# A change to a kernel

A Trainium2 kernel in raw Bass. Each change is traced through the code before it is run; then its result is given, and at the end why.

## The inputs

From the reference program:

~~~python
kernel_name = 'mk_sandwich_d1_jaxref_r4_e9ebc0'
_drawn_inputs = setup_inputs
def setup_inputs(seed: int=0):
    np.random.seed(seed)
    _w = jnp.asarray
    def _L0_attn_setup():
        import jax, jax.numpy as jnp
        import numpy as np
        B, S, HIDDEN = (2, 512, 1024)
        TP = 2
        PART = HIDDEN // TP
        NUM_HEADS = 16 // TP
        HEAD_DIM = PART // NUM_HEADS
        MASKED_BIAS = -10000.0
        key = jax.random.key(seed)
        k_x, k_wq, k_bq, k_wo, k_bo = jax.random.split(key, 5)
        x = jax.random.normal(k_x, (B, S, HIDDEN), dtype=jnp.float32)
        w_qkv = jax.random.normal(k_wq, (3 * PART, HIDDEN), dtype=jnp.float32) * 0.02
        b_qkv = jax.random.normal(k_bq, (3 * PART,), dtype=jnp.float32) * 0.02
        w_o = jax.random.normal(k_wo, (HIDDEN, PART), dtype=jnp.float32) * 0.02
        b_o = jax.random.normal(k_bo, (HIDDEN,), dtype=jnp.float32) * 0.02
        return {'x': x, 'w_qkv': w_qkv, 'b_qkv': b_qkv, 'w_o': w_o, 'b_o': b_o}
    _L0_attn_in = _L0_attn_setup()
    def _L0_ffn_setup():
        import jax, jax.numpy as jnp
        import numpy as np
        RANKS = (8, 16, 32, 64)
        TOPK = 1
        SCALING = 1.0 / 4
        key = jax.random.key(seed)
        ks = jax.random.split(key, 7)
        D_IN, D_OUT, MAX_R, N_RANKS = (1024, 1024, 64, len(RANKS))
        B_, S_ = (4, 512)
        return {'hidden_states': jax.random.normal(ks[0], (B_, S_, D_IN), jnp.float32), 'W': jax.random.normal(ks[1], (D_OUT, D_IN), jnp.float32) * 0.02, 'b': jax.random.normal(ks[2], (D_OUT,), jnp.float32) * 0.02, 'A': jax.random.normal(ks[3], (MAX_R, D_IN), jnp.float32) * 0.02, 'B': jnp.zeros((D_OUT, MAX_R), jnp.float32) + jax.random.normal(ks[4], (D_OUT, MAX_R), jnp.float32) * 0.02, 'gate_w': jax.random.normal(ks[5], (N_RANKS, D_IN), jnp.float32) * 0.02, 'gate_b': jax.random.normal(ks[6], (N_RANKS,), jnp.float32) * 0.02}
    _L0_ffn_in = _L0_ffn_setup()
    _d = {'L0_attn_x': _L0_attn_in['x'], 'L0_attn_w_qkv': _L0_attn_in['w_qkv'], 'L0_attn_b_qkv': _L0_attn_in['b_qkv'], 'L0_attn_w_o': _L0_attn_in['w_o'], 'L0_attn_b_o': _L0_attn_in['b_o'], 'L0_ffn_W': _L0_ffn_in['W'], 'L0_ffn_b': _L0_ffn_in['b'], 'L0_ffn_A': _L0_ffn_in['A'], 'L0_ffn_B': _L0_ffn_in['B'], 'L0_ffn_gate_w': _L0_ffn_in['gate_w'], 'L0_ffn_gate_b': _L0_ffn_in['gate_b']}
    _x0 = _d['L0_attn_x']
    _d['L0_attn_x'] = jax.random.normal(jax.random.fold_in(jax.random.key(seed), 1), (8, 512, 1024), dtype=_x0.dtype)
    del _x0
    return _d
def setup_inputs(seed=0):
    import zlib
    import numpy as np
    out = dict(_drawn_inputs(seed))
    spreads = {}
    factors = {'L0_ffn_b': 3.238, 'L0_ffn_gate_b': 22.242}
    for name, (base, spread) in spreads.items():
        noise = np.random.default_rng([zlib.crc32(name.encode()), seed]).standard_normal(out[name].shape)
        drawn = base * np.exp(spread * noise) if base else spread * noise
        out[name] = jnp.asarray(drawn.astype(out[name].dtype))
    for name, factor in factors.items():
        out[name] = (out[name] * factor).astype(out[name].dtype)
    return out
~~~

## The kernel

This version passes the check below. Parts that the changes do not touch are left out, as marked.

~~~python
from collections import namedtuple
from contextlib import ExitStack
import concourse.bass as bass
from concourse import mybir
ALU = mybir.AluOpType
ACT = mybir.ActivationFunctionType
AX = mybir.AxisListType
F32 = mybir.dt.float32
F32R = mybir.dt.float32r
U32 = mybir.dt.uint32
# ... lines 11 to 17 stand in the diff
            return ctx.enter_context(nc.sbuf_tensor(name, shape, dt))
# ... lines 19 to 23 left out
class Output:
    AHEAD = 4
    def __init__(self, nc, ctx, whole, S, D, PART, R, NAG):
        def sb(name, shape, dt, c=ctx):
            return c.enter_context(nc.sbuf_tensor(name, shape, dt))
        def sem(name):
            return whole.enter_context(nc.semaphore(name))
        KD, KV = D // P, PART // P
        self.R, self.KV = R, KV
# ... lines 33 to 96 left out
def attention_phase(nc, whole, x, wqkvT, bqk, bv, valsT, wl_late, vals_stored, ps_o, C, W, woT, bo, wagT, BT, gb):
    NB, S, D = x.shape
    E = wqkvT.shape[1]
    PART = E // 3
    HD = 64
    NH = PART // HD
    NPAIR = NH // 2
    KD = D // P
    NT = S // P
    assert NT == 4 and NH == 8 and S == 512
    PT_OFF = [0, 512, 896, 1152]
    PT_N = 1280
# ... lines 109 to 115 stand in the diff
        ([("v", 2, 0, WHOLE)], [("v", 3, 0, WHOLE)]),
# ... lines 117 to 141 left out
    with ExitStack() as ctx:
        def sb(name, shape, dt, c=ctx):
            return c.enter_context(nc.sbuf_tensor(name, shape, dt))
        def sem(name):
            return whole.enter_context(nc.semaphore(name))
# ... lines 147 to 161 left out
        with ExitStack() as early:
# ... lines 163 to 168 stand in the diff
        masked = sb("masked", [P, 1], F32)
        cnt = sb("cnt", [P, 4], F32)
        bqk_s = sb("bqk_s", [P, 2 * NPAIR], F32)
        bv_s = sb("bv_s", [HD, NH], F32)
        stats = sb("stats", [P, NT, 12], F32)
        mv = sb("mv", [P, NT, 2], F32)
        var_eps = sb("var_eps", [P, NT], F32)
        rstd = sb("rstd", [P, NT], F32)
        nmean = sb("nmean", [P, NT], F32)
        shift0 = sb("shift0", [P, 1], F32)
        mone = sb("mone", [P, 1], F32)
        hold = sb("hold", [1, 15], F32)
        nm = sb("nm", [P, 2, 4], F32)
        acc = sb("acc", [P, 2, 4], F32)
        wm = sb("wm", [P, 2, 4], F32)
# ... lines 184 to 190 stand in the diff
        ps_v = ctx.enter_context(nc.psum_tensor("ps_v", [P, 512], F32))
        x_landed = [sem(f"x_landed{i}") for i in range(NT)]
# ... lines 193 to 202 left out
        xn_ready = sem("xn_ready")
# ... lines 204 to 210 stand in the diff
        x_full = sem("x_full")
# ... lines 212 to 223 left out
        q_low = sem("q_low")
# ... lines 225 to 230 stand in the diff
        mask_done = sem("mask_done")
        max_done = sem("max_done")
        nm_ready = sem("nm_ready")
        exp_done = sem("exp_done")
        cw_done = sem("cw_done")
        den_ready = sem("den_ready")
        rden_ready = sem("rden_ready")
        wn_done = sem("wn_done")
        d_ready = sem("d_ready")
        p_ready = sem("p_ready")
        pv_done = sem("pv_done")
        vlo_done = sem("vlo_done")
        vals_ready = sem("vals_ready")
# ... lines 244 to 261 stand in the diff
        W_CHUNKS = [[k] for k in range(KD)] + [[k, k + 1] for k in range(0, KD, 2)]
# ... lines 263 to 406 left out
        def gpsimd(pool):
            def layernorm(t, b):
                n, q = 4 * b + t, t
                pool.wait_ge(mv_ready, n + 1)
                pool.tensor_tensor(var_eps[:, q:q + 1], mv[:, q, 1:2], eps[:, :], ALU.add).then_inc(ve_done, 1)
# ... lines 412 to 414 left out
                pool.drain()
                if isinstance(b, int) and n == 0:
                    pool.tensor_tensor(shift0[:, :], nmean[:, q:q + 1], rstd[:, q:q + 1], ALU.mult).then_inc(x0_shift, 1)
                    return
                at = x_tile(t, b)
                pool.tensor_scalar(at, at, nmean[:, q:q + 1], rstd[:, q:q + 1], ALU.add, ALU.mult)\
                    .then_inc(xn_ready, 1)
            def denominator(h, b):
                H, q = 8 * b + h, h % 2
                pool.wait_ge(exp_done, H + 1)
                pool.tensor_tensor(cw[:, q, :], wm[:, q, :], cnt[:, :], ALU.mult).then_inc(cw_done, 1)
                pool.wait_ge(cw_done, H + 1)
                pool.tensor_tensor(den[:, q, :], cw[:, q, :], acc[:, q, :], ALU.add).then_inc(den_ready, 1)
            def weights(h, b):
                H, q = 8 * b + h, h % 2
                pool.wait_ge(rden_ready, H + 1)
# ... lines 431 to 446 stand in the diff
                    if g == 0 or t == 1:
                        pool.wait_ge(x_hi_act, 6 * b + 4 * g + t - 5)
                    else:
                        pool.wait_ge(q_full, 4 * b)
                        pool.wait_ge(x_raw, 8 * b - 6 + 2 * t)
                        pool.tensor_tensor(hold[:, 1 + t:2 + t], mone[0:1, :], mone[0:1, :], ALU.mult)
                        pool.tensor_scalar(x_place(xTh, t, g), x_turned(t, b, g), 1.0, 1.0, ALU.mult, ALU.mult)\
                            .then_inc(x_hi_pool, 1)
                        pool.wait_ge(x_hi_pool, 2 * b + t - 3)
                    pool.tensor_tensor(x_place(xTl, t, g), x_turned(t, b, g), x_place(xTh, t, g).bitcast(F32),
                                       ALU.subtract).then_inc(x_lo_pool, 1)
# ... lines 458 to 470 left out
            def next_low(n):
                _, _, raw_place, hi, lo = W.chunks[n]
                pool.wait_ge(next_hi, n + 1)
                pool.tensor_tensor(lo, raw_place, hi.bitcast(F32), ALU.subtract).then_inc(next_lo_pool, 1)
            def tile_scale(c, row, n):
                pool.wait_ge(W.mv_ready[c], n + 1)
                pool.tensor_tensor(W.var_eps[row], W.mv[row][:, 1:2], eps[:, :], ALU.add)
                pool.drain()
                pool.tensor_tensor(W.rstd[row], W.var_eps[row], mhalf[:, :], ALU.pow)
                pool.drain()
# ... lines 481 to 488 left out
            def last_body(b):
                turns = ((W.z_done, 2), (W.zf_done, 2), (W.out_done, 2), (W.x2_full, 2), (W.x1_done, 2),
                         (W.out_stored[0], 16), (W.out_stored[1], 16), (W.f_done, 3))
                for at, (done, turn) in enumerate(turns):
                    pool.memset(hold[:, 5 + at:6 + at], 0.0).then_inc(done, turn)
# ... lines 494 to 521 left out
            for i in range(NT):
                pool.memset(cnt[:, i:i + 1], float(S - (i + 1) * P)).then_inc(consts, 1)
# ... lines 524 to 530 stand in the diff
            pool.wait_ge(consts, 13)
# ... lines 532 to 535 left out
            for t in range(NT):
                layernorm(t, 0)
            pool.wait_ge(w_hi, 1)
            pool.tensor_tensor(wl_chunk(0), raw_chunk(0), wh_chunk(0).bitcast(F32), ALU.subtract).then_inc(w0_lo, 1)
# ... lines 540 to 542 left out
        def vector(dve):
            def layernorm_stats(t, b):
# ... lines 545 to 550 left out
                dve.drain()
                dve.bn_aggr(mv[:, q, :], stats[:, q, :]).then_inc(mv_ready, 1)
            def x0_low(t):
                for g in range(2):
                    dve.wait_ge(x0_hi, 2 * t + g + 1)
                    dve.tensor_tensor(x_place(xTl, t, g), x0_bank(t, g)[:, :].rearrange("p (k t) -> p k t", k=4),
                                      x_place(xTh, t, g).bitcast(F32), ALU.subtract).then_inc(x_lo_dve, 1)
# ... lines 558 to 560 left out
            def x_low(g, b):
                for t in ((2, 3) if g == 0 else (0,)):
                    dve.wait_ge(x_hi_act, 6 * b + 4 * g + t - 5)
                    dve.tensor_tensor(x_place(xTl, t, g), x_turned(t, b, g), x_place(xTh, t, g).bitcast(F32),
                                      ALU.subtract).then_inc(x_lo_dve, 1)
            def p_lo(h, g, b):
                n = PT_GROUP[g][1] // P
                dve.wait_ge(t_hi, 3 * (8 * b + h) + g + 1)
                dve.tensor_tensor(LOW_GROUPS[g].rearrange("p (n c) -> p n c", n=n),
                                  ps_t[g % 2][:, 0:n * P].rearrange("p (n c) -> p n c", n=n),
                                  HIGH_GROUPS[g].bitcast(F32), ALU.subtract).then_inc(t_lo, 1)
# ... lines 572 to 579 left out
            def k_lo(p, b):
                dve.wait_ge(k_high, 4 * b + p + 1)
                for s in range(2):
                    own = slice(0, HD) if s == 0 else slice(HD, P)
                    last = dve.scalar_tensor_tensor(
                        out=kst[p % 2][own, s, 1, :], in0=k_bank(p, b)[own, :],
                        scalar=bqk_s[own, NPAIR + p:NPAIR + p + 1],
# ... lines 587 to 595 stand in the diff
                dve.wait_ge(s_done, H + 1)
                dve.memset(hold[:, 0:1], 0.0).then_inc(held, 1)
                m = maskf[:, :].bitcast(U32)
                diag = ps_s[:, 384:1536].rearrange("p (i c) -> p i c", c=384)[:, :, 0:P]
                dve.copy_predicated(diag, m.unsqueeze(1).to_broadcast([P, 3, P]),
                                    masked[:, :].unsqueeze(1).to_broadcast([P, 3, P])).then_inc(mask_done, 1)
                dve.copy_predicated(ps_s[:, 896:1024], m, masked[:, :].to_broadcast([P, P])).then_inc(mask_done, 1)
# ... lines 603 to 609 left out
            def reciprocal(h, b):
                dve.wait_ge(den_ready, 8 * b + h + 1)
                dve.reciprocal(rden[:, h % 2, :], den[:, h % 2, :]).then_inc(rden_ready, 1)
            def vals_sum(h, b):
# ... lines 614 to 616 left out
                dve.scalar_tensor_tensor(out=vt[0:HD, :], in0=ps_v[0:HD, :], scalar=bv_s[:, h:h + 1],
                                         in1=vt[HD:P, :], op0=ALU.add, op1=ALU.add).then_inc(vals_ready, 1)
            def next_low(n):
                _, _, raw_place, hi, lo = W.chunks[n]
                dve.wait_ge(next_hi, n + 1)
                dve.tensor_tensor(lo, raw_place, hi.bitcast(F32), ALU.subtract).then_inc(next_lo, 1)
            def tile_vals_low(n):
                dve.wait_ge(W.v_hi, n + 1)
                dve.tensor_tensor(W.vl[:, n % 2, :, :], W.vraw[:, n % 2, :, :], W.vh[:, n % 2, :, :].bitcast(F32),
                                  ALU.subtract).then_inc(W.v_ready, 1)
            def tile_out(n, half, statistics=True):
# ... lines 628 to 631 left out
                dve.tensor_tensor(W.y[n][:, cols], ps_j[half][:, :], W.bo_s[:, cols], ALU.add).then_inc(W.y_done, 1)
                if not statistics:
                    return
                dve.drain()
                dve.bn_stats(W.stats[0][:, 6 * half:6 * half + 6], W.y[n][:, cols])
                if half == 1:
                    dve.drain()
                    dve.bn_aggr(W.mv[n], W.stats[0]).then_inc(W.mv_ready[0], 1)
            def tile_statistics(n):
# ... lines 641 to 643 left out
                dve.drain()
                dve.bn_aggr(W.mv[4], W.stats[1]).then_inc(W.mv_ready[1], 1)
            def product_statistics(n):
                for half in range(2):
                    dve.bn_stats(W.stats[0][:, 6 * half:6 * half + 6], W.y[n][:, PART * half:PART * half + PART])
                dve.drain()
                dve.bn_aggr(W.mv[n], W.stats[0]).then_inc(W.mv_ready[0], 1)
            def tile_low():
                for g in range(2):
                    dve.wait_ge(W.x2_hi, g + 1)
                    dve.tensor_tensor(W.x2Tl[0][:, 4 * g:4 * g + 4, :],
                                      ps_s[:, 512 * g:512 * g + 512].rearrange("p (k t) -> p k t", k=4),
                                      W.x2Th[0][:, 4 * g:4 * g + 4, :].bitcast(F32), ALU.subtract).then_inc(W.x2_lo, 1)
            def lows(h, part, b):
                for kind, p, row, ks in between(BETWEEN, h, part, b):
                    if ks is not FIRST:
                        {"q": q_lo, "k": k_lo, "v": v_lo}[kind](p, row)
            def body(b):
# ... lines 662 to 667 stand in the diff
                        x_low(0, b + 1)
# ... lines 669 to 692 left out
                    if h not in SOON:
# ... lines 694 to 699 stand in the diff
                        x_low(1, b + 1)
            def last_body(b):
# ... lines 702 to 707 left out
                p_lo(0, 0, b)
# ... lines 709 to 716 stand in the diff
                reciprocal(2, b)
# ... lines 718 to 799 left out
        def scalar(act):
# ... lines 801 to 810 left out
            def x_back(t, g, b):
                act.wait_ge(x_full, 8 * b - 7 + 2 * t + g)
                act.activation(x_half(t, b, g), x_bank(t, g)[:, :], ACT.Copy).then_inc(x_raw, 1)
            def x_high(g, b):
# ... lines 815 to 818 left out
                for t in range(4 if g == 0 else 2):
                    act.wait_ge(x_raw, 8 * b - 7 + 2 * t + g)
                    act.activation(x_place(xTh, t, g), x_turned(t, b, g), ACT.Copy).then_inc(x_hi_act, 1)
            def p_hi(h, g, b):
                n = PT_GROUP[g][1] // P
# ... lines 824 to 833 stand in the diff
                    own = slice(0, HD) if s == 0 else slice(HD, P)
# ... lines 835 to 837 left out
            def k_hi(p, b):
                act.wait_ge(k_full, 4 * b + p + 1)
                for s in range(2):
                    own = slice(0, HD) if s == 0 else slice(HD, P)
                    last = act.activation(kst[p % 2][own, s, 0, :], k_bank(p, b)[own, :], ACT.Identity,
                                          bias=bqk_s[own, NPAIR + p:NPAIR + p + 1])
# ... lines 844 to 849 stand in the diff
                H, q = 8 * b + h, h % 2
                act.wait_ge(nm_ready, H + 1)
                act.activation(wm[:, q, 0:3], nm[:, q, 0:3], ACT.Exp, bias=masked[:, :])
                for i in range(NT):
                    n = (i + 1) * P
                    last = act.activation(pr[:, q, S_OFF[i]:S_OFF[i] + n], ps_s[:, S_OFF[i]:S_OFF[i] + n], ACT.Exp,
                                          bias=nm[:, q, i:i + 1], accum_out=acc[:, q, i:i + 1])
# ... lines 857 to 863 stand in the diff
                what, _, raw_place, hi, _ = W.chunks[n]
                act.wait_ge(next_landed[n], 32 if what == "B" else 16)
                act.activation(hi, raw_place, ACT.Copy).then_inc(next_hi, 1)
            def tile_vals_high(n):
# ... lines 868 to 870 left out
                act.activation(W.vh[:, n % 2, :, :], W.vraw[:, n % 2, :, :], ACT.Copy).then_inc(W.v_hi, 1)
            def tile_norm(out_, in_, c, row, done, n=0):
# ... lines 873 to 875 left out
                for half in range(2):
                    cols = slice(PART * half, PART * half + PART)
                    act.activation(out_[:, cols], in_[:, cols], ACT.Identity, scale=W.rstd[row], bias=W.shift[row])\
                        .then_inc(done, 1)
# ... lines 880 to 885 left out
            def highs(h, part, b):
                for kind, p, row, ks in between(BETWEEN, h, part, b):
                    if ks is not FIRST:
                        {"q": q_hi, "k": k_hi, "v": v_hi}[kind](p, row)
            def backs(h, place, b):
                for t, g in turned(h, place):
# ... lines 892 to 899 stand in the diff
# ... lines 900 to 903 left out
                    if h < NH and h not in LATE_EXPS:
# ... lines 905 to 926 left out
# ... lines 927 to 932 stand in the diff
# ... lines 933 to 937 left out
# ... lines 938 to 945 stand in the diff
# ... lines 946 to 948 left out
# ... lines 949 to 955 stand in the diff
# ... lines 956 to 959 left out
# ... lines 960 to 966 stand in the diff
                p_hi(3, 1, b)
# ... lines 968 to 974 stand in the diff
# ... lines 975 to 977 left out
# ... lines 978 to 984 stand in the diff
                vals_lo_part(4, b)
                tile_vals_high(3)
# ... lines 987 to 993 stand in the diff
                p_hi(6, 0, b)
# ... lines 995 to 1001 stand in the diff
                p_hi(7, 0, b)
# ... lines 1003 to 1009 stand in the diff
                tile_vals_high(4)
            def split_w(n):
                act.wait_ge(w_landed[n % RAW], 16 * (n // RAW + 1))
                act.activation(wh_chunk(n), raw_chunk(n), ACT.Copy).then_inc(w_hi, 1)
# ... lines 1014 to 1029 left out
            with act.Fori(0, NB - 1) as b:
                body(b)
            last_body(NB - 1)
        def last_low(dve):
            _, _, raw_place, hi, lo = W.chunks[W.B]
            dve.wait_ge(next_hi, W.B + 1)
            dve.tensor_tensor(lo, raw_place, hi.bitcast(F32), ALU.subtract).then_inc(next_lo, 1)
# ... lines 1037 to 1066 stand in the diff
                if o <= at < o + n:
                    last = pe.transpose(ps_t[g % 2][:, at - o:at - o + P],
                                        pr[:, h % 2, S_OFF[i] + j * P:S_OFF[i] + (j + 1) * P], ident[:, :])
# ... lines 1070 to 1077 stand in the diff
            def transpose_x0(t):
# ... lines 1079 to 1089 left out
            def transpose_x(t, g, b):
                pe.wait_ge(xn_ready, 4 * b + t + 1)
                if (t, g) == (0, 0):
                    pe.wait_ge(v_low, 4 * b)
# ... lines 1094 to 1105 left out
            def bank_free(kind, p, b, last):
                if kind == "k":
                    if p == 3 and not last:
                        pe.wait_ge(x_raw, 8 * b + 4)
                    elif p == 2:
                        pe.wait_ge(v_low, 4 * b + 3)
# ... lines 1112 to 1121 left out
            def project(kind, p, b, ks, last=False):
                ps = (k_bank if kind == "k" else q_bank)(p, b)
                first = isinstance(b, int) and b == 0 and p < 2
# ... lines 1125 to 1127 left out
                if (kind, p) == ("k", 0) and not first:
# ... lines 1129 to 1132 left out
                    for w, xT in ((wh, xTh), (wl, xTh), (wh, xTl)):
# ... lines 1134 to 1136 left out
                        for k in ks:
                            done = pe.matmul(ps[:, :], w[:, k, c:c + P], xT[:, k, :],
                                             start=(k == 0 and w is wh and xT is xTh),
                                             stop=(k == KD - 1 and xT is xTl), skip_group_check=True)
                else:
                    for k in ks:
                        for w, xT in ((wh, xTh), (wh, xTl), (wl, xTh)):
                            done = pe.matmul(ps[:, :], w[:, k, c:c + P], xT[:, k, :],
                                             start=(k == 0 and w is wh and xT is xTh), stop=(k == KD - 1 and w is wl),
                                             skip_group_check=True)
# ... lines 1147 to 1150 left out
            def chunk(k, w, xT, first=0, last=S):
                for kind, ps in (("k", ps_j[0]), ("q", ps_j[1])):
                    c = (kind == "k") * PART
                    done = pe.matmul(ps[:, first:last], w[:, k, c:c + P], xT[:, k, first:last],
# ... lines 1155 to 1158 left out
            def project_v(t, b, ks):
# ... lines 1160 to 1168 left out
                for k in ks:
                    w_high = wh_v[:, k, :]
                    for xT, w in ((xTh, w_high), (xTh, wl_values(k)), (xTl, w_high)):
                        done = pe.matmul(ps_j[t % 2][:, :], xT[:, k, t * P:(t + 1) * P], w,
# ... lines 1173 to 1191 left out
            def tile_product(n, half, ks):
                if ks[0] == 0:
                    pe.wait_ge(W.v_ready, n + 1)
                    if n == 0:
                        pe.wait_ge(next_lo, W.KV - 1)
                        pe.wait_ge((k_low, q_low)[half], 4 * NB)
                    else:
                        pe.wait_ge(W.y_done, 2 * n - 1 + half)
                for k in ks:
                    if (n, half, k) == (0, 0, W.KV - 1):
                        pe.wait_ge(next_lo, W.KV)
                    for a, w in ((W.vh, W.woh), (W.vh, W.wol), (W.vl, W.woh)):
                        done = pe.matmul(ps_j[half][:, :], a[:, n % 2, k, :], w[:, k, PART * half:PART * half + PART],
                                         start=(k == 0 and a is W.vh and w is W.woh), stop=(k == W.KV - 1 and a is W.vl))
                if ks[-1] == W.KV - 1:
                    done.then_inc(W.o_full, 1)
            def transpose_tile():
                pe.wait_ge(exp_done, 8 * NB)
                for g in range(2):
                    pe.wait_ge(W.x2n_ready, g + 1)
                    for k in range(4):
                        done = pe.transpose(ps_s[:, 512 * g + k * P:512 * g + (k + 1) * P],
                                            W.x2n[:, (4 * g + k) * P:(4 * g + k + 1) * P], ident[:, :])
                    done.then_inc(W.x2_full, 1)
            def step(kind, p, row, ks, last):
                if kind == "v":
                    project_v(p, row, ks)
                else:
# ... lines 1220 to 1232 stand in the diff
            def body(b):
                for h in range(SLOTS):
                    if h < NH and h != BEHIND and h not in AHEAD:
                        scores(h, b)
                    steps(h, 0, b)
# ... lines 1238 to 1246 left out
                    steps(h, 1, b)
                    turns(h, 2, b)
                    if h + 1 in AHEAD:
                        scores(h + 1, b)
# ... lines 1251 to 1265 stand in the diff
                        transpose_p(pe, h - 1, 0, b)
                        transpose_p(pe, h - 1, 1, b)
                    if h < 4:
                        steps(h, 1, b, True)
                    else:
                        tile_product(h - 4, 0, whole)
                    if h + 1 < NH:
# ... lines 1273 to 1281 stand in the diff
                transpose_p(pe, NH - 1, 0, b)
                transpose_p(pe, NH - 1, 1, b)
                tile_product(3, 1, whole[3:])
            pe.wait_ge(consts, 15)
            for t in range(NT - 1):
# ... lines 1287 to 1295 left out
            pe.wait_ge(x0_hi, 2 * NT)
# ... lines 1297 to 1299 left out
            pe.wait_ge(x_lo_dve, 2 * NT)
# ... lines 1301 to 1309 left out
            pe.wait_ge(w_ready, len(W_CHUNKS) - 1)
# ... lines 1311 to 1318 stand in the diff
    R = W.R
# ... lines 1320 to 1328 left out
    KD = D // P
    KV = PART // P
    H = 512
    LAST_PIECES = [(0, H), (H, H + H // 2), (H + H // 2, D)]
    with ExitStack() as ctx:
        def sb(name, shape, dt, c=ctx):
            return c.enter_context(nc.sbuf_tensor(name, shape, dt))
        def sem(name):
            return whole.enter_context(nc.semaphore(name))
# ... lines 1338 to 1460 left out
        def vector(dve, last_low):
# ... lines 1462 to 1466 left out
            def attention_out(b, i):
                n, at = 4 * b + i, y[i % 4]
# ... lines 1469 to 1508 left out
            def v_low(b, i):
# ... lines 1510 to 1575 left out
        def scalar(act):
# ... lines 1577 to 1601 left out
            def u_transposed(n):
                act.wait_ge(ut_full, n + 1)
                act.activation(uT[:, :], ps_u[:, 0:P], ACT.Copy).then_inc(ut_ready, 1)
# ... lines 1605 to 1632 left out
            act.activation(ident_r[:, :], C.ident[:, :], ACT.Copy).then_inc(ident_ready, 1)
            second_norm(0, 1)
            body(0, False, True)
# ... lines 1636 to 1642 stand in the diff
                for half in range(2):
                    pe.wait_ge(y_done, 2 * n - 1 + half)
                    cols = slice(H * half, H * half + H)
                    for k in range(KV):
                        for a, w in ((vh, woh), (vh, wol), (vl, woh)):
                            last = pe.matmul(ps_o[:, half, :], a[:, i % 2, k, :], w[:, k, cols],
                                             start=(k == 0 and a is vh and w is woh), stop=(k == KV - 1 and a is vl))
# ... lines 1650 to 1675 left out
            def ffn(b, i, last_tiles, first=False):
# ... lines 1677 to 1680 left out
                for m, g in enumerate(BANK_ORDER):
                    cols = slice(GW * g, GW * g + GW)
                    pe.wait_ge(f_done, 3 * n + m + 1)
                    for k in range(KD):
                        if m == 0 and k in LOW_READY:
                            pe.wait_ge(next_lo, KV + LOW_READY[k])
                        elif m == 0 and k >= KD - 2:
                            pe.wait_ge(next_lo_pool, 5 + k - (KD - 2))
                        for a, w in ((xh, wagh), (xh, wagl), (xl, wagh)):
                            last = pe.matmul(ps_f[:, g, 0:GW], a[:, k, :], w[:, k, cols],
                                             start=(k == 0 and a is xh and w is wagh), stop=False,
# ... lines 1692 to 1699 stand in the diff
                            pe.wait_ge(us_ready, n + 1)
                            if first:
# ... lines 1702 to 1715 left out
                else:
                    pe.wait_ge(ut_ready, n + 1)
                    pe.wait_ge(next_lo, KV + 3)
# ... lines 1719 to 1729 left out
def build(nc, valsT, wl_late, out, x, wqkvT, bqk, bv, woT, bo, wagT, bf, gb, BT):
    with ExitStack() as whole:
        C = Constants(nc, whole, gb.shape[0], x.shape[1])
        with ExitStack() as room:
            W = Output(nc, room, whole, *x.shape[1:], woT.shape[0], BT.shape[0], wagT.shape[1])
        vals_stored = whole.enter_context(nc.semaphore("vals_stored"))
        ps_o = whole.enter_context(nc.psum_tensor("ps_o", [P, 2, 512], F32))
        attention = attention_phase(nc, whole, x, wqkvT, bqk, bv, valsT, wl_late, vals_stored, ps_o, C, W, woT, bo, wagT, BT,
                                    gb)
        output = output_phase(nc, whole, x, valsT, vals_stored, ps_o, C, W, bf, out)
# ... lines 1740 to 1749 left out
        def _(dve):
            attention.vector(dve)
            output.vector(dve, attention.last_low)
        @block.scalar
        def _(act):
            attention.scalar(act)
            output.scalar(act)
# ... lines 1757 to 1763 stand in the diff
    import concourse.bacc as bacc
# ... lines 1765 to 1768 left out
    part = b_qkv.shape[0] // 3
    arrays = {
        "x": c(x),
        "wqkvT": c(np.asarray(L0_attn_w_qkv).T),
        "bqk": c(b_qkv[:2 * part].reshape(-1, P).T),
        "bv": c(b_qkv[2 * part:].reshape(-1, 64).T),
# ... lines 1775 to 1777 left out
        "bf": c(L0_ffn_b),
# ... lines 1779 to 1785 stand in the diff
    wl_late = nc.dram_tensor("wl_late", (P, 2, part), F32, kind="Internal").ap()
    out = nc.dram_tensor("out", x.shape, F32, kind="ExternalOutput").ap()
    build(nc, valsT, wl_late, out, **aps)
    r = run_bass_kernel_spmd(nc, [{f"in_{k}": a for k, a in arrays.items()}], core_ids=[0])
    return r.results[0]["out"]
~~~

## The check

Each version is built for the chip and then run in the instruction-level simulator with its race detector on. The run must end, and the outputs must be finite and agree with the reference within bounds. A version can fail by a data race, a semaphore race, a deadlock, NaN or inf, wrong values, a read of memory that it has not written, or a refusal by the build. The simulator fills memory that was never written with NaN and refuses most reads of bytes that still belong to an earlier tile.

## Change 1, to the kernel above

~~~diff
--- before.py
+++ after.py
@@ -11,7 +11,7 @@
 P = 128
 EPS = 1e-5
 MASKED = -10000.0
-Programs = namedtuple("Programs", "sync gpsimd vector scalar tensor last_transposes last_weights last_values last_low", defaults=(None,) * 4)
+Programs = namedtuple("Programs", "sync gpsimd vector scalar tensor last_transposes last_values last_low", defaults=(None,) * 3)
 class Constants:
     def __init__(self, nc, ctx, NG, S):
         def sb(name, shape, dt):
@@ -109,7 +109,7 @@
     PT_GROUP = [(0, 512), (512, 512), (1024, 256)]
     PT_BLOCKS = [(i, j, PT_OFF[j] + (i - j) * P) for j in range(NT) for i in range(j, NT)]
     S_OFF = {3: 0, 2: 512, 0: 896, 1: 1024}
-    W_STEP, HIGH_AT, DIAGONAL_AT, LOW_AT, ROOM = 5, (11, 1, 4, 15), 6, 16, 26
+    LOW_AT, DIAGONAL_AT, ROOM = 10, 20, 26
     WHOLE, FIRST, SECOND = range(KD), range(KD // 2), range(KD // 2, KD)
     BETWEEN = [
         ([("v", 0, 0, WHOLE), ("v", 1, 0, WHOLE)], []),
@@ -163,6 +163,10 @@
             raw = sb("raw", [P, RAW, 2 * PART], F32, early)
         v = sb("v", [P, NT, NH, 2 * HD], F32R)
         PT = sb("PT", [P, ROOM * P], F32R)
+        totals = sb("totals", [P, NH, 2 * HD], F32R)
+        vsum = sb("vsum", [P, PART], F32)
+        vsum_h = sb("vsum_h", [P, PART], F32R)
+        vsum_l = sb("vsum_l", [P, PART], F32R)
         ones = sb("ones", [P, 2], F32R)
         pr = sb("pr", [P, 2, PT_N], F32)
         maskf = sb("maskf", [P, P], F32)
@@ -184,7 +188,7 @@
         cw = sb("cw", [P, 2, 4], F32)
         den = sb("den", [P, 2, 4], F32)
         rden = sb("rden", [P, 2, 4], F32)
-        wn = sb("wn", [P, 2, 4], F32)
+        wn = sb("wn", [P, 2, 4], F32R)
         ps_s = ctx.enter_context(nc.psum_tensor("ps_s", [P, 3 * 512], F32))
         ps_j = [ps_o[:, i, :] for i in range(2)]
         ps_t = [ctx.enter_context(nc.psum_tensor(f"ps_t{i}", [P, 512], F32)) for i in range(2)]
@@ -204,7 +208,6 @@
         t_full = [sem(f"t_full{i}") for i in range(2)]
         t_hi = sem("t_hi")
         t_lo = sem("t_lo")
-        wt_ready = sem("wt_ready")
         x0_full = sem("x0_full")
         x0_hi = sem("x0_hi")
         x0_lo = sem("x0_lo")
@@ -225,6 +228,12 @@
         v_full = sem("v_full")
         v_high = sem("v_high")
         v_low = sem("v_low")
+        vsum_ready = sem("vsum_ready")
+        vsum_high = sem("vsum_high")
+        vsum_low = sem("vsum_low")
+        totals_full = sem("totals_full")
+        totals_high = sem("totals_high")
+        totals_low = sem("totals_low")
         k_dup = [sem(f"k_dup{i}") for i in range(2)]
         s_done = sem("s_done")
         held = sem("held")
@@ -244,18 +253,11 @@
         next_landed = [sem(f"next_landed{n}") for n in range(len(W.chunks))]
         next_hi = sem("next_hi")
         next_lo, next_lo_pool = W.next_lo, W.next_lo_pool
-        def blocks(first, *steps):
-            whole_room = PT[:, :]
-            return bass.AP(tensor=whole_room.tensor, offset=first * P,
-                           ap=[whole_room.ap[0], *([step * P, count] for step, count in steps), [1, P]])
-        HIGH_ROWS = [blocks(HIGH_AT[0], (1, 4)), blocks(0, (1, 4)), blocks(0, (HIGH_AT[2], 2), (W_STEP, 2)),
-                     blocks(0, (W_STEP, 4))]
+        HIGH_ROWS = [PT[:, PT_OFF[j]:PT_OFF[j] + (NT - j) * P] for j in range(NT)]
         LOW_ROWS = [PT[:, LOW_AT * P + PT_OFF[j]:LOW_AT * P + PT_OFF[j] + (NT - j) * P] for j in range(NT)]
-        P32 = HIGH_AT[2] + W_STEP
-        HIGH_GROUPS = [blocks(HIGH_AT[0], (1, 4)), blocks(HIGH_AT[1], (1, 4)), blocks(P32, (HIGH_AT[3] - P32, 2))]
+        HIGH_GROUPS = [PT[:, o:o + n] for o, n in PT_GROUP]
         LOW_GROUPS = [PT[:, LOW_AT * P + o:LOW_AT * P + o + n] for o, n in PT_GROUP]
-        W_SPREAD = blocks(0, (W_STEP, 3))
-        W_DIAGONAL = PT[:, DIAGONAL_AT * P:(DIAGONAL_AT + 3) * P]
+        DIAGONALS = [PT[:, (DIAGONAL_AT + 3 * q) * P:(DIAGONAL_AT + 3 * q + 3) * P] for q in range(2)]
         xf = x.rearrange("b s d -> (b s) d")
         vf = valsT.rearrange("b c t -> (b c) t")
         ident, mhalf, eps, vt = C.ident, C.mhalf, C.eps, C.vt
@@ -431,16 +433,18 @@
                 pool.tensor_tensor(wn[:, q, :], wm[:, q, :], rden[:, q, :], ALU.mult).then_inc(wn_done, 1)
             def diagonal(h, b):
                 H, q = 8 * b + h, h % 2
-                pool.wait_ge(wn_done, H + 1)
-                pool.wait_ge(wt_ready, 1 + H)
-                pool.tensor_tensor(W_DIAGONAL.rearrange("p (i t) -> p i t", i=3),
+                pool.wait_ge(pv_done, H + 1)
+                pool.tensor_tensor(DIAGONALS[q].rearrange("p (i t) -> p i t", i=3),
                                    ident[:, :].unsqueeze(1).to_broadcast([P, 3, P]),
-                                   wn[:, q, 0:3].unsqueeze(2).to_broadcast([P, 3, P]), ALU.mult).then_inc(d_ready, 1)
+                                   wn[:, q, 0:3].bitcast(F32).unsqueeze(2).to_broadcast([P, 3, P]), ALU.mult)\
+                    .then_inc(d_ready, 1)
             def normalise(h, b):
                 H, q = 8 * b + h, h % 2
+                pool.wait_ge(wn_done, H + 1)
                 for i in range(NT):
                     at = pr[:, q, S_OFF[i]:S_OFF[i] + (i + 1) * P]
-                    last = pool.tensor_scalar(at, at, rden[:, q, i:i + 1], 1.0, ALU.mult, ALU.mult)
+                    last = pool.tensor_scalar(at, at, rden[:, q, i:i + 1], wn[:, q, i:i + 1].bitcast(F32),
+                                              ALU.mult, ALU.subtract)
                 last.then_inc(p_ready, 1)
             def split_x(g, b, tiles):
                 for t in tiles:
@@ -524,7 +528,7 @@
             pool.memset(wm[:, :, :], 0.0).then_inc(consts, 1)
             pool.memset(ones[:, :].bitcast(F32), 1.0).then_inc(consts, 1)
             pool.memset(hold[:, 1:2], 0.0).then_inc(vals_ready, 1)
-            pool.memset(hold[:, 14:15], 0.0).then_inc(wt_ready, 1)
+            pool.memset(hold[:, 14:15], 0.0).then_inc(pv_done, 2)
             pool.memset(hold[:, 2:3], 0.0).then_inc(vals_stored, 16)
             pool.memset(hold[:, 0:1], 0.0).then_inc(held, 1)
             pool.memset(hold[:, 13:14], 0.0).then_inc(xn_ready, 1)
@@ -587,9 +591,22 @@
                         in1=kst[p % 2][own, s, 0, :].bitcast(F32), op0=ALU.add, op1=ALU.subtract)
                 last.then_inc(k_low, 1)
             def v_lo(t, b):
+                if t > 0:
+                    dve.wait_ge(v_full, 4 * b + t + 1)
+                    dve.wait_ge(v_low, 4 * b + t)
+                    done = dve.tensor_tensor(vsum[:, :], ps_j[t % 2][:, :], vsum[:, :], ALU.add)
+                    if t == NT - 1:
+                        done.then_inc(vsum_ready, 1)
                 dve.wait_ge(v_high, 4 * b + t + 1)
                 dve.tensor_tensor(v[:, t, :, HD:2 * HD], ps_j[t % 2][:, :].rearrange("p (h c) -> p h c", h=NH),
                                   v[:, t, :, 0:HD].bitcast(F32), ALU.subtract).then_inc(v_low, 1)
+            def vsum_lo(b):
+                dve.wait_ge(vsum_high, b + 1)
+                dve.tensor_tensor(vsum_l[:, :], vsum[:, :], vsum_h[:, :].bitcast(F32), ALU.subtract).then_inc(vsum_low, 1)
+            def totals_lo(b):
+                dve.wait_ge(totals_high, b + 1)
+                dve.tensor_tensor(totals[:, :, HD:2 * HD], ps_t[1][:, :].rearrange("p (h c) -> p h c", h=NH),
+                                  totals[:, :, 0:HD].bitcast(F32), ALU.subtract).then_inc(totals_low, 1)
             def scores_max(h, b):
                 H, q = 8 * b + h, h % 2
                 dve.wait_ge(held, 1 + H)
@@ -662,6 +679,8 @@
                 for h in range(SLOTS):
                     if h < NH and h != BARE + 1:
                         scores_max(h, b)
+                    if h == 2:
+                        totals_lo(b)
                     if 1 <= h <= 3:
                         layernorm_stats(0 if h == 1 else h, b + 1)
                     if h == X_SLOT:
@@ -694,6 +713,8 @@
                         lows(h, 0, b)
                     if h != BARE:
                         lows(h, 1, b)
+                    if h == 1:
+                        vsum_lo(b)
                     if 1 <= h <= NH and h not in (BARE, BARE + 1):
                         p_lo(h - 1, 2, b)
                     if h == X_SLOT:
@@ -709,8 +730,10 @@
                 p_lo(0, 1, b)
                 reciprocal(1, b)
                 v_lo(3, b)
+                vsum_lo(b)
                 p_lo(0, 2, b)
                 scores_max(2, b)
+                totals_lo(b)
                 vals_sum(0, b)
                 p_lo(1, 0, b)
                 p_lo(1, 1, b)
@@ -824,10 +847,13 @@
                 act.wait_ge(t_full[g % 2], 2 * (8 * b + h) + g // 2 + 1)
                 act.activation(HIGH_GROUPS[g], ps_t[g % 2][:, 0:n * P].rearrange("p (n c) -> p n c", n=n), ACT.Copy)\
                     .then_inc(t_hi, 1)
-            def masked_spread(h, b):
-                act.wait_ge(t_full[1], 2 * (8 * b + h) + 2)
-                act.activation(W_SPREAD, ps_t[1][:, 0:3 * P].rearrange("p (n c) -> p n c", n=3), ACT.Copy)\
-                    .then_inc(wt_ready, 1)
+            def vsum_hi(b):
+                act.wait_ge(vsum_ready, b + 1)
+                act.activation(vsum_h[:, :], vsum[:, :], ACT.Copy).then_inc(vsum_high, 1)
+            def totals_hi(b):
+                act.wait_ge(totals_full, b + 1)
+                act.activation(totals[:, :, 0:HD], ps_t[1][:, :].rearrange("p (h c) -> p h c", h=NH), ACT.Copy)\
+                    .then_inc(totals_high, 1)
             def q_hi(p, b):
                 act.wait_ge(q_full, 4 * b + p + 1)
                 for s in range(2):
@@ -844,6 +870,8 @@
                 last.then_inc(k_high, 1)
             def v_hi(t, b):
                 act.wait_ge(v_full, 4 * b + t + 1)
+                if t == 0:
+                    act.activation(vsum[:, :], ps_j[0][:, :], ACT.Copy)
                 act.activation(v[:, t, :, 0:HD], ps_j[t % 2][:, :].rearrange("p (h c) -> p h c", h=NH), ACT.Copy)\
                     .then_inc(v_high, 1)
             def exps(h, b):
@@ -857,7 +885,7 @@
                 last.then_inc(exp_done, 1)
             def vals_lo_part(h, b):
                 H = 8 * b + h
-                act.wait_ge(pv_done, H + 1)
+                act.wait_ge(pv_done, H + 3)
                 act.wait_ge(vals_ready, 1 + H)
                 act.activation(vt[HD:P, :], ps_v[HD:P, :], ACT.Copy).then_inc(vlo_done, 1)
             def next_high(n):
@@ -892,8 +920,8 @@
                     x_back(t, g, b + 1)
             def body(b):
                 for h in range(SLOTS):
-                    if h >= 2:
-                        masked_spread(h - 2, b)
+                    if h == 2:
+                        totals_hi(b)
                     if h == BARE + 2:
                         highs(h - 1, 0, b)
                     if h == X_SLOT:
@@ -927,6 +955,8 @@
                     backs(h, 2, b)
                     if h not in (3, BARE):
                         highs(h, 1, b)
+                    if h == 1:
+                        vsum_hi(b)
                     if 1 <= h <= NH and h not in (BARE, BARE + 1):
                         p_hi(h - 1, 2, b)
             def last_body(b):
@@ -938,8 +968,9 @@
                 p_hi(0, 0, b)
                 p_hi(0, 1, b)
                 v_hi(3, b)
+                vsum_hi(b)
                 p_hi(0, 2, b)
-                masked_spread(0, b)
+                totals_hi(b)
                 exps(2, b)
                 vals_lo_part(0, b)
                 p_hi(1, 0, b)
@@ -949,7 +980,6 @@
                 next_high(1)
                 next_high(2)
                 p_hi(1, 2, b)
-                masked_spread(1, b)
                 q_hi(2, b)
                 exps(3, b)
                 p_hi(2, 0, b)
@@ -960,7 +990,6 @@
                 next_high(3)
                 p_hi(2, 2, b)
                 tile_vals_high(1)
-                masked_spread(2, b)
                 q_hi(3, b)
                 exps(4, b)
                 p_hi(3, 0, b)
@@ -968,7 +997,6 @@
                 vals_lo_part(2, b)
                 p_hi(3, 2, b)
                 next_high(W.wag[0])
-                masked_spread(3, b)
                 next_high(W.wag[1])
                 exps(5, b)
                 p_hi(4, 0, b)
@@ -978,7 +1006,6 @@
                 p_hi(4, 2, b)
                 for k in (2, 3):
                     next_high(W.wag[k])
-                masked_spread(4, b)
                 exps(6, b)
                 p_hi(5, 0, b)
                 p_hi(5, 1, b)
@@ -987,7 +1014,6 @@
                 tile_norm(W.z, W.y[0], 0, 0, W.z_done)
                 p_hi(5, 2, b)
                 next_high(W.wag[4])
-                masked_spread(5, b)
                 for k in (5, 6):
                     next_high(W.wag[k])
                 exps(7, b)
@@ -995,7 +1021,6 @@
                 p_hi(6, 1, b)
                 vals_lo_part(5, b)
                 p_hi(6, 2, b)
-                masked_spread(6, b)
                 tile_norm(W.x2n, W.x1[0], 1, 4, W.x2n_ready)
                 next_high(W.wag[7])
                 tile_high()
@@ -1003,7 +1028,6 @@
                 p_hi(7, 1, b)
                 vals_lo_part(6, b)
                 p_hi(7, 2, b)
-                masked_spread(7, b)
                 tile_norm(W.z, W.y[1], 0, 1, W.z_done, 1)
                 vals_lo_part(7, b)
                 next_high(W.B)
@@ -1037,30 +1061,32 @@
         def values(pe, h, b):
             H = 8 * b + h
             pe.wait_ge(t_lo, 3 * H + 3)
-            pe.wait_ge(wt_ready, 1 + H + 1)
             if h == 0:
                 pe.wait_ge(v_low, 4 * b + 4)
             pe.wait_ge(vals_ready, 1 + H)
             for j in range(NT):
-                pe.matmul(ps_v[:, :], v[:, j, h, :], HIGH_ROWS[j], start=(j == 0), stop=False, skip_group_check=True)
-                last = pe.matmul(ps_v[:, j * P:], v[:, j, h, :], LOW_ROWS[j], start=False, stop=(j == NT - 1),
-                                 skip_group_check=True)
-            last.then_inc(pv_done, 1)
-        def masked_weights(pe, h, b):
-            H = 8 * b + h
+                for rows in (HIGH_ROWS[j], LOW_ROWS[j]):
+                    pe.matmul(ps_v[:, j * P:], v[:, j, h, :], rows, start=(j == 0 and rows is HIGH_ROWS[0]), stop=False,
+                              skip_group_check=True)
             pe.wait_ge(d_ready, H + 1)
-            pe.wait_ge(t_lo, 3 * H + 2)
-            pe.matmul(ps_t[1][:, 0:3 * P], ones[:, 0:1].to_broadcast([P, P]), W_DIAGONAL,
-                      start=True, stop=True).then_inc(t_full[1], 1)
+            if h == 0:
+                pe.wait_ge(totals_low, b + 1)
+            pe.matmul(ps_v[:, 0:3 * P], totals[:, h, :], DIAGONALS[h % 2], start=False, stop=True,
+                      skip_group_check=True).then_inc(pv_done, 1)
+        def value_totals(pe, b):
+            pe.wait_ge(vsum_low, b + 1)
+            pe.wait_ge(t_lo, 3 * 8 * b + 2)
+            for part in (vsum_h, vsum_l):
+                last = pe.matmul(ps_t[1][:, :], ones[:, 0:1].to_broadcast([P, P]), part[:, :],
+                                 start=(part is vsum_h), stop=(part is vsum_l))
+            last.then_inc(totals_full, 1)
         def transpose_p(pe, h, g, b):
             H = 8 * b + h
             if g == 0:
                 pe.wait_ge(p_ready, H + 1)
                 if h > 0:
                     pe.wait_ge(t_lo, 3 * H)
-            elif g == 1:
-                pe.wait_ge(wt_ready, 1 + H)
-            else:
+            elif g == 2:
                 pe.wait_ge(t_lo, 3 * H + 1)
             o, n = PT_GROUP[g]
             for i, j, at in PT_BLOCKS:
@@ -1070,8 +1096,6 @@
             last.then_inc(t_full[g % 2], 1)
         def last_transposes(pe):
             transpose_p(pe, NH - 1, 2, NB - 1)
-        def last_weights(pe):
-            masked_weights(pe, NH - 1, NB - 1)
         def last_values(pe):
             values(pe, NH - 1, NB - 1)
         def tensor(pe):
@@ -1220,13 +1244,13 @@
                     project(kind, p, row, ks, last)
             def steps(h, part, b, last=False):
                 items = between(BETWEEN_LAST if last else BETWEEN, h, part, b)
-                if part == 0 and h >= 2 and len(items) == 1:
+                if part == 0 and h == 2:
                     kind, p, row, ks = items[0]
                     items = [(kind, p, row, ks[:len(ks) // 2]), (kind, p, row, ks[len(ks) // 2:])]
                 for n, (kind, p, row, ks) in enumerate(items):
                     step(kind, p, row, ks, last)
-                    if n == 0 and part == 0 and h >= 2:
-                        masked_weights(pe, h - 2, b)
+                    if n == 0 and part == 0 and h == 2:
+                        value_totals(pe, b)
             def turns(h, place, b):
                 for t, g in turned(h, place):
                     transpose_x(t, g, b + 1)
@@ -1251,15 +1275,13 @@
                     if 1 <= h <= NH:
                         transpose_p(pe, h - 1, 2, b)
             def last_body(b):
-                whole, first, second = range(W.KV), range(W.KV // 2), range(W.KV // 2, W.KV)
+                whole = range(W.KV)
                 scores(0, b)
                 for h in range(NH):
                     if h < 5:
                         steps(h, 0, b, True)
                     else:
-                        tile_product(h - 5, 1, first)
-                        masked_weights(pe, h - 2, b)
-                        tile_product(h - 5, 1, second)
+                        tile_product(h - 5, 1, whole)
                     if h >= 2:
                         values(pe, h - 2, b)
                     if h >= 1:
@@ -1273,9 +1295,7 @@
                         scores(h + 1, b)
                     if h >= 1:
                         transpose_p(pe, h - 1, 2, b)
-                tile_product(3, 1, whole[:1])
-                masked_weights(pe, NH - 2, b)
-                tile_product(3, 1, whole[1:2])
+                tile_product(3, 1, whole[:2])
                 values(pe, NH - 2, b)
                 transpose_tile()
                 tile_product(3, 1, whole[2:3])
@@ -1311,8 +1331,7 @@
             with pe.Fori(0, NB - 1) as b:
                 body(b)
             last_body(NB - 1)
-        return Programs(sync, gpsimd, vector, scalar, tensor, last_transposes, last_weights, last_values,
-                        last_low)
+        return Programs(sync, gpsimd, vector, scalar, tensor, last_transposes, last_values, last_low)
 def output_phase(nc, whole, x, valsT, vals_stored, ps_o, C, W, bf, out):
     NB, S, D = x.shape
     PART = valsT.shape[1]
@@ -1636,7 +1655,7 @@
             with act.Fori(1, NB - 1) as b:
                 body(b, False)
             body(NB - 1, True)
-        def tensor(pe, last_transposes, last_weights, last_values):
+        def tensor(pe, last_transposes, last_values):
             def attention_product(b, i):
                 n = 4 * b + i
                 pe.wait_ge(v_ready, n + 1)
@@ -1692,8 +1711,6 @@
                                              skip_group_check=True)
                         if first and g == 2 and k == 0:
                             last_transposes(pe)
-                        if first and g == 2 and k == 2:
-                            last_weights(pe)
                         if first and g == 2 and k == KD // 2:
                             last_values(pe)
                         if g == 1 and k == (0 if last_tiles else KD - 3):
@@ -1757,7 +1774,7 @@
         @block.tensor
         def _(pe):
             attention.tensor(pe)
-            output.tensor(pe, attention.last_transposes, attention.last_weights, attention.last_values)
+            output.tensor(pe, attention.last_transposes, attention.last_values)
 def kernel(L0_attn_x, L0_attn_w_qkv, L0_attn_b_qkv, L0_attn_w_o, L0_attn_b_o, L0_ffn_W, L0_ffn_b, L0_ffn_A,
            L0_ffn_B, L0_ffn_gate_w, L0_ffn_gate_b):
     import numpy as np
@@ -1779,7 +1796,7 @@
         "gb": c(L0_ffn_gate_b),
         "BT": c(np.asarray(L0_ffn_B).T),
     }
-    nc = bacc.Bacc("TRN2", target_bir_lowering=False, num_devices=1)
+    nc = bacc.Bacc("TRN2", target_bir_lowering=False, num_devices=1, dynamic_dma_scratch_size=1024)
     aps = {k: nc.dram_tensor(f"in_{k}", a.shape, mybir.dt.from_np(a.dtype), kind="ExternalInput").ap()
            for k, a in arrays.items()}
     valsT = nc.dram_tensor("valsT", (x.shape[0], part, x.shape[1]), F32, kind="Internal").ap()
~~~

### Trace

1. Hunks, in order.
- `Programs` loses `last_weights`.
- Layout: `LOW_AT` 16→10, `DIAGONAL_AT` 6→20, `ROOM` 26 kept.
- New SBUF: `totals`, `vsum`, `vsum_h`, `vsum_l`. `wn` becomes F32R.
- `wt_ready` goes; six `vsum_*`/`totals_*` semaphores come.
- `HIGH_ROWS`, `HIGH_GROUPS` become plain slices of `PT`; `DIAGONALS` gets two slots.
- Pool: `diagonal` waits on `pv_done`; `normalise` waits on `wn_done` and subtracts `wn`; `pv_done` starts at 2.
- DVE: `v_lo` accumulates `vsum`; `vsum_lo` and `totals_lo` are added.
- ACT: `masked_spread` goes; `vsum_hi`, `totals_hi` and a copy in `v_hi` come; `vals_lo_part` waits for H+3.
- PE: `values` absorbs the diagonal product, `value_totals` replaces `masked_weights`, `transpose_p` loses its g=1 wait, and `steps`/`last_body` are recut.
- Output phase drops `last_weights`; the build sets `dynamic_dma_scratch_size=1024`.

2. Arithmetic. Row tile i needs softmax weights on keys j≤i and weight `wn` on every masked key. The new form stores `P*rden - wn` for j≤i, then adds `wn` times the sum of v over all 512 keys. For masked keys this leaves `wn`; for the others `wn` cancels. Tile 3 has `wm` zeroed by `pool.memset(wm[:, :, :], 0.0)`, and exp fills only 0:3, so `wn` is 0 there and columns 0:3P suffice. `wn` is stored as F32R, and the same stored value is subtracted through `bitcast(F32)`, so its rounding cancels. `totals` has high and low in columns 0:64 and 64:128, so they land on the two halves of `ps_v`, which `vals_sum` adds.

3. `PT` layout. High is blocks 0–9 (1280 columns), low 10–19, diagonals 20–22 and 23–25; the room is 26. Group 0 is columns 0–511 (j=0), group 1 is 512–1023 (j=1 and the first block of j=2), group 2 is 1024–1279. These match `PT_OFF`. The j=0 row is 512 wide, so the sole `start` covers all of `ps_v`; every later product accumulates onto written columns.

4. Space. `totals` is 8·128·4 = 4096 B and the three `vsum` buffers 2048 B each: 10240 B more. The Trainium skill's SBUF page gives a 16 KiB descriptor scratch; shrinking it to 1024 B frees 15360 B, if that argument counts bytes per partition. Growth is covered.

5. Can a diagonal slot be overwritten while PE reads it? `pool.memset(...).then_inc(pv_done, 2)`, then one increment per head. `diagonal` waits for H+1. H=0 wants 1 and H=1 wants 2, both given by the seed. H=2 wants 3, so head 0's product has finished; H=62 wants 63, so head 60's has. Slot h%2 is safe. ACT waits for H+3: head 0 needs 3, the seed plus its own product. PE's first increment follows `d_ready`, which follows the seed on Pool, so no other mixture meets it.

6. `diagonal` no longer waits on `wn_done`; `normalise` does. The Pool line order that calls them is left out. `wn` is per partition, so the same core writes and reads each row; whether `normalise` precedes is not printed.

7. `vsum` chain. For t=0 ACT copies `ps_j[0]` into `vsum`, then writes `v` and increments `v_high`; ACT is strict FIFO. DVE t=1 waits `v_low >= 4b+1`, which came after `v_high >= 4b+1`, so the copy is seen. t=2 waits 4b+2, and t=3 waits 4b+3, each after the preceding sum. `vsum_hi` waits `vsum_ready`, `vsum_lo` waits `vsum_high`. At b+1 ACT overwrites `vsum` only after `totals_hi(b)`, whose `totals_full` follows `vsum_low(b)`. Closed by `pe.wait_ge(vsum_low, b + 1)`.

8. Does the sum collide in PSUM? For t>0 DVE waits only `v_full >= 4b+t+1` and `v_low >= 4b+t`, then reads `ps_j[t % 2]`. ACT's `v_hi(t)` waits on the same `v_full` and reads the same bank, all partitions. Nothing orders the two reads. The Trainium skill's PSUM page counts simultaneous reads by ScalarE and VectorE of one bank and quadrant as a collision. For t=1, both may start at once. Neither access writes PSUM, so the bytes cannot be stale in a detector that looks for a write in each pair; whether this detector also flags two reads is not shown. This stays open as a hazard. PE's next write to the bank follows `v_low`, which follows both reads.

9. `ps_t[1]`. `value_totals` waits `t_lo >= 24b+2`, so `p_lo(0,1)` has read head 0's group 1. Next writer is `transpose_p(1, 1)`, whose old wait is gone. In `last_body` slot 2, `values(0)` is issued first and waits `totals_low >= b+1`; PE writes in order, so ACT and DVE have both finished with the bank. For later heads, g=0 waits `t_lo >= 3H`, which covers group 1 of the previous head. The loop body's corresponding lines are left out.

10. Reuse of `totals`, `vsum_h`, `vsum_l` at b+1: the new `totals_full` follows head 7's product on PE, which completes in order, so writing `totals` is safe. `vsum_h` is written by ACT after it waited `totals_full(b)`; `vsum_l` by DVE after `totals_high(b)`. All closed.

11. Deadlock in the last body. DVE: `v_lo(3)`, `vsum_lo`, `p_lo(0,2)`, `scores_max(2)`, `totals_lo`. ACT: `v_hi(3)`, `vsum_hi`, `p_hi(0,2)`, `totals_hi`, `exps(2)`. PE: scores(2) and `transpose_p(0,2)` in slot 1, then `value_totals` and `values(0)` in slot 2. `vsum_hi` needs only DVE's earlier sum; `totals_hi` needs PE, which needs `vsum_low`. `totals_lo` sits after `scores_max(2)`, whose scores were issued earlier. No cycle.

12. `steps`: at h=2 the list is replaced by halves of `items[0]`, without the old length test. A second item would vanish; the table row for slot 2 is left out, so this is unsettled. `tile_product` over `whole`, then `whole[:2]`, `[2:3]`, `[3:]` covers k=0..3.

13. Operands. `vsum` sums take one PSUM and one SBUF input; Pool touches SBUF only; F32R outputs feed F32R matmuls; both pointer scalars in `normalise` are F32.

14. Forecast: the riskiest new access is DVE's read of `ps_j[t % 2]` beside ACT's read in `v_hi`. No line orders that pair; its data hazards against PE are closed by `v_low`, and it matters only if paired reads are flagged. All printed write/read pairs close, so a pass is more likely, with a bank conflict as the next possibility.

Verdict before the run: it passes the check (chance of passing: 66 in 100).

### Result

The version failed with a data race.

~~~text
PsumBankConflict: PSUM bank conflict (core 0): DVE READ(ps_o) and the earlier Activation READ(ps_o) both use PSUM bank 1, partitions 0-31, and nothing orders them: the earlier instruction is Activation instruction #38 and engine DVE is only synchronized with Activation instructions through #37.
Prior Instruction I-2821 : ACT Activation wait:S[v_full]>=R[Activation_tmp_2818] out=[dt.float32r@v_set+1024:[[4096, 128], [128, 8], [1, 64]]] in=[dt.float32@ps_o_set+512:[[1024, 128], [1, 512]], 0, 1, 0] func=ActivationFunctionType.Copy  update:S[v_high]++1
Current Instruction I-1279 : DVE TensorTensor wait:S[v_low]>=R[DVE_tmp_1271] out=[dt.float32@vsum_set:[[512, 128], [1, 512]]] in=[dt.float32@ps_o_set+512:[[1024, 128], [1, 512]], dt.float32@vsum_set:[[512, 128], [1, 512]]] op=AluOpType.add 
~~~

## Trying a fix

Step 8 found this unordered pair. The message gives its t=1 case: Activation #38 (I-2821) copies bank 1 into `v`, while DVE's `vsum` add (I-1279) knows Activation only through #37. The add must wait for `v_high`, which the later subtraction already awaits.

~~~diff
--- before.py
+++ after.py
@@ -592,11 +592,10 @@
                 last.then_inc(k_low, 1)
             def v_lo(t, b):
+                dve.wait_ge(v_high, 4 * b + t + 1)
                 if t > 0:
-                    dve.wait_ge(v_full, 4 * b + t + 1)
                     dve.wait_ge(v_low, 4 * b + t)
                     done = dve.tensor_tensor(vsum[:, :], ps_j[t % 2][:, :], vsum[:, :], ALU.add)
                     if t == NT - 1:
                         done.then_inc(vsum_ready, 1)
-                dve.wait_ge(v_high, 4 * b + t + 1)
                 dve.tensor_tensor(v[:, t, :, HD:2 * HD], ps_j[t % 2][:, :].rearrange("p (h c) -> p h c", h=NH),
                                   v[:, t, :, 0:HD].bitcast(F32), ALU.subtract).then_inc(v_low, 1)
~~~

`v_high` at 4b+t+1 follows ACT's read of the bank, and ACT had already waited for `v_full`, so both DVE reads come after PE and ACT. The `v_low` wait still orders the `vsum` chain. No count changes, and no deadlock arises: the same wait stood just below the add, and ACT's `v_hi(3)`, which raises `v_high`, comes before `vsum_hi`, which waits for the add's `vsum_ready`. The remaining risk is a second fault in the Pool order or the loop slots, which are left out. Chance of passing: 85 in 100.

The patched version deadlocked.

~~~text
DeadlockException: Deadlock detected!
simulate(): machine quiescent with 36 timeline(s) still parked — deadlock:
  core 0 I-1392: parked on SemWait { wait: SyncWait { sync_type: semaphore, id: 151, ant_name: Some("t_hi"), wait_mode: sem_ge_reg, wait_value: None, wait_reg: Some("DVE_tmp_1389") }, receive_overhead_ns: 7 }
  core 0 I-2871: parked on SemWait { wait: SyncWait { sync_type: semaphore, id: 150, ant_name: Some("t_full1"), wait_mode: sem_ge_reg, wait_value: None, wait_reg: Some("Activation_tmp_2866") }, receive_overhead_ns: 8 }
  core 0 I-2873: parked on DeviceAcquire { device: Engine { engine: Activation, component: WAIT_STAGE }, role: OTHER, parts: DeviceParts { mask: 65535, mode: 0 } }
  core 0 I-4038: parked on DeviceAcquire { device: Engine { engine: PE, component: WAIT_STAGE }, role: OTHER, parts: DeviceParts { mask: 65535, mode: 0 } }
[cut]
~~~

### A second try, on top of the first

The first fault is gone: no bank conflict is reported, and a deadlock that it hid now shows. The message, cut after four entries, has Activation's I-2871 waiting on `t_full1` and DVE's I-1392 on `t_hi`. `p_hi` waits for `2 * (8 * b + h) + g // 2 + 1`. That counted two increments of `t_full[1]` per head, from group 1's transposes and from `masked_weights`. The change removed the second, and `value_totals` raises `totals_full` instead. For head 1, group 1 the wait asks for 3, but heads 0 and 1 give 2. Head 2's transposes cannot help: `transpose_p` first needs `t_lo` at 6. Group 1 must count 8b+h+1; groups 0 and 2 still raise `t_full[0]` twice. Correcting this wait avoids an artificial increment.

~~~diff
--- before.py
+++ after.py
@@ -844,5 +844,5 @@
             def p_hi(h, g, b):
                 n = PT_GROUP[g][1] // P
-                act.wait_ge(t_full[g % 2], 2 * (8 * b + h) + g // 2 + 1)
+                act.wait_ge(t_full[g % 2], (8 * b + h if g == 1 else 2 * (8 * b + h)) + g // 2 + 1)
                 act.activation(HIGH_GROUPS[g], ps_t[g % 2][:, 0:n * P].rearrange("p (n c) -> p n c", n=n), ACT.Copy)\
                     .then_inc(t_hi, 1)
~~~

Head H's group 1 now waits for H+1, exactly the number of group-1 transposes issued through that head, and the next one follows `t_lo` of this head, so the count cannot run ahead. Both the loop and the last body use this `p_hi`. No space changes. What may remain is a second fault in left-out lines, such as slot 2 of the loop or the Pool order. Chance of passing: 77 in 100.

The patched version passed the check.

The second run passes, and after the first no bank conflict is reported: both faults are cured. Only the overlap of the two bank reads is given up. The `p_hi` hunk was not run alone, and the patched version was not run on a chip.

Two statements in the forecasts need correcting. The first placed the remaining risk in left-out lines; the fault stood in printed `p_hi`. "the next one follows `t_lo` of this head" rests on left-out lines from head 7 to the next head 0, since `transpose_p` has `if h > 0:`. The count is safe there all the same: PE raises `t_full[1]` in program order, so the next increment comes after those that the wait counted.

## Why change 1 failed

Two engines' reads of one PSUM bank and quadrant must be ordered too. The message states this, and the Trainium skill's PSUM page agrees: such reads collide and mostly return wrong data. Before change 1, `dve.wait_ge(v_high, 4 * b + t + 1)` stood ahead of `v_lo`'s only read of the bank. Change 1 put a second read above that wait. A chip would be harmed whenever the two overlap, which the shared `v_full` trigger makes likely (not run).

For the deadlock the rule is a count: a wait may ask for no more increments than can arrive without the waiting instruction or anything queued behind it.

The trace in hindsight. Step 8 found the exact pair and left it open, with this as the reason it might pass: "Neither access writes PSUM, so the bytes cannot be stale in a detector that looks for a write in each pair". Nothing printed describes such a detector. The page it cited counts read against read, and the check runs a race detector, so two reads that nothing orders were reason enough to forecast a failure. Step 14's "it matters only if paired reads are flagged" is false: by that page, colliding reads go wrong on a chip whether or not a check flags them.

Step 11's "No cycle" is false as well: no step counted `t_full[1]`. Step 1 noted that `value_totals` replaces `masked_weights`, but `p_hi` stood unchanged in the diff's context lines and its wait was not recounted. The race stopped the run before this fault could show. The run of the first try bore it out, and the patched version no longer has it.

To carry over. When a read of a PSUM bank is added, order it against every other engine's access to the same bank and quadrant, reads included, since two reads collide too. When a removed block carried an increment, recount every wait on that semaphore.
